# A change to a kernel

A Trainium2 kernel in raw Bass. Each change is traced through the code before it is run; then its result is given, and at the end why.

## The inputs

From the reference program:

~~~python
kernel_name = 'mk_gnn_resnorm_d1_gnn_r8_63f9d4'
_drawn_inputs = setup_inputs
def setup_inputs(seed: int=0):
    np.random.seed(seed)
    _w = jnp.asarray
    def _rec_inputs():
        import jax
        import jax.numpy as jnp
        _gk = jax.random.key(seed)
        x = -0.000202 + 1 * jax.random.normal(jax.random.fold_in(_gk, 1), (6250, 128), jnp.float32)
        src = jax.random.randint(jax.random.fold_in(_gk, 2), (100000,), 0, 6250, jnp.int32)
        dst = jax.random.randint(jax.random.fold_in(_gk, 3), (100000,), 0, 6250, jnp.int32)
        _o = jnp.argsort(dst, stable=True)
        src = src[_o]
        dst = dst[_o]
        edge_attr_128 = -8.16379e-05 + 0.999858 * jax.random.normal(jax.random.fold_in(_gk, 12), (100000, 128), jnp.float32)
        return (x, src, dst, edge_attr_128)
    x, src, dst, edge_attr_128 = _rec_inputs()
    def _L0_gnn_setup():
        import jax, jax.numpy as jnp
        import numpy as np
        N_NODES = 6250
        N_EDGES = 100000
        D_IN = 128
        N_HEADS = 8
        D_OUT = 16
        key = jax.random.key(seed)
        ks = jax.random.split(key, 10)
        HD = N_HEADS * D_OUT
        nfeat = jax.random.normal(ks[0], (N_NODES, D_IN), dtype=jnp.float32)
        efeat = jax.random.normal(ks[1], (N_EDGES, D_IN), dtype=jnp.float32)
        src = jax.random.randint(ks[2], (N_EDGES,), 0, N_NODES, dtype=jnp.int32)
        dst = jax.random.randint(ks[3], (N_EDGES,), 0, N_NODES, dtype=jnp.int32)
        W_fc = jax.random.normal(ks[4], (D_IN, HD), dtype=jnp.float32) * 0.05
        attn_l = jax.random.normal(ks[5], (N_HEADS, D_OUT), dtype=jnp.float32) * 0.05
        attn_r = jax.random.normal(ks[6], (N_HEADS, D_OUT), dtype=jnp.float32) * 0.05
        bias = jnp.zeros((HD,), dtype=jnp.float32)
        W_e = jax.random.normal(ks[7], (D_IN, HD), dtype=jnp.float32) * 0.05
        b_e = jnp.zeros((HD,), dtype=jnp.float32)
        return {'nfeat': nfeat, 'efeat': efeat, 'src': src, 'dst': dst, 'W_fc': W_fc, 'attn_l': attn_l, 'attn_r': attn_r, 'bias': bias, 'W_e': W_e, 'b_e': b_e}
    _L0_gnn_all = _L0_gnn_setup()
    _L0_gnn_in = {k: v for k, v in _L0_gnn_all.items() if k in ('W_fc', 'attn_l', 'attn_r', 'bias', 'W_e', 'b_e')}
    del _L0_gnn_all
    return {'x': x, 'src': src, 'dst': dst, 'edge_attr_128': edge_attr_128, 'L0_gnn_W_fc': _L0_gnn_in['W_fc'], 'L0_gnn_attn_l': _L0_gnn_in['attn_l'], 'L0_gnn_attn_r': _L0_gnn_in['attn_r'], 'L0_gnn_bias': _L0_gnn_in['bias'], 'L0_gnn_W_e': _L0_gnn_in['W_e'], 'L0_gnn_b_e': _L0_gnn_in['b_e']}
def setup_inputs(seed=0):
    import zlib
    import numpy as np
    out = dict(_drawn_inputs(seed))
    spreads = {'L0_gnn_bias': (0.0, 0.1), 'L0_gnn_b_e': (0.0, 0.1)}
    factors = {'L0_gnn_attn_l': 3.013, 'L0_gnn_attn_r': 8.0}
    for name, (base, spread) in spreads.items():
        noise = np.random.default_rng([zlib.crc32(name.encode()), seed]).standard_normal(out[name].shape)
        drawn = base * np.exp(spread * noise) if base else spread * noise
        out[name] = jnp.asarray(drawn.astype(out[name].dtype))
    for name, factor in factors.items():
        out[name] = (out[name] * factor).astype(out[name].dtype)
    return out
~~~

## The kernel

This version passes the check below. Parts that the changes do not touch are left out, as marked.

~~~python
import numpy as np
import concourse.bass as bass
from concourse import mybir
from contextlib import ExitStack
F32 = mybir.dt.float32
I32 = mybir.dt.int32
BF16 = mybir.dt.bfloat16
ENG = mybir.EngineType
ALU = mybir.AluOpType
ACT = mybir.ActivationFunctionType
AX = mybir.AxisListType
P = 128
BIG = float(2.0 ** 100)
DEN_FLOOR = 1e-30
LN_EPS = 1e-5
SLOPE = 0.2
def top(v):
    return v.bitcast(BF16)[..., 1::2]
class Chain:
    def __init__(self, eng, sem, base):
        self.eng, self.sem, self.base, self.n = eng, sem, base, 0
    def done(self, ins):
        ins.then_inc(self.sem, 1)
        self.n += 1
    def after(self):
        self.eng.wait_ge(self.sem, self.base + self.n)
def gat_layer(nc, x, src, dst, ef, w_fc, attn_l, attn_r, bias, w_e, b_e, out):
    N, D = x.shape
    H, DH = attn_l.shape
    EPAD = src.shape[0]
    ET = EPAD // P
    NT = -(-N // P)
    TAIL = N - (NT - 1) * P
    MC = 16
    COLS = ET + NT + (-(ET + NT)) % MC
    NM = COLS // MC
    NB = -(-COLS // P)
    CP = NB * P
    KD = NT
    RING = 3
    Q = 4
    QC = MC // Q
    ONE, HF, EX, ROW = D, D + 1, 2 * D + 1, 2 * D + 1 + H
    RS = ROW + 1
    TW = D + H
    WC = D + 2 * H
    assert NM == 1 + RING * ((NM - 1) // RING) and MC * H == P
    XC = 4
    NXC = (NT - 1) // XC
    assert NXC % 2 == 0 and NXC * XC == NT - 1
    EB = 7
    NEB = NT // EB
    assert NEB * EB == NT
    with ExitStack() as ctx:
        def sb(name, shape, dt=F32):
            return ctx.enter_context(nc.sbuf_tensor(name, shape, dt))
        def sem(name):
            return ctx.enter_context(nc.semaphore(name))
        ctx.enter_context(nc.allow_non_contiguous_dma(reason="small tables, and one column of dst"))
        node_table = nc.dram_tensor("node_table", (N, TW), F32, kind="Internal").ap()
        tk_dram = nc.dram_tensor("tk_dram", (2, CP), I32, kind="Internal").ap()
        acc = sb("acc", [P, (NT + 1) * RS])
        rows = sb("rows", [P, RING, MC, RS])
        S = sb("S", [P, RING, MC, P])
        Sb = sb("Sb", [P, RING, MC, P], BF16)
        ST = sb("ST", [P, MC, P], BF16)
        er_tab = sb("er_tab", [P, (NT + 1) * H])
        er_rest = sb("er_rest", [P, 2, (NT + 1) * H])
        er3 = sb("er3", [P, (NT + 1) * 3 * H], BF16)
# ... lines 70 to 74 left out
        lastT = sb("lastT", [P, CP])
        startT = sb("startT", [P, CP])
        srcT = sb("srcT", [P, CP], I32)
        kmask = sb("kmask", [P, 3, CP])
        ktab = sb("ktab", [1, CP], I32)
        ttab = sb("ttab", [1, CP], I32)
        src_now = sb("src_now", [P, RING, MC], I32)
        start_rep = sb("start_rep", [P, MC, H])
        el_now = sb("el_now", [P, MC, H])
        startS = sb("startS", [P, P])
        runmax = sb("runmax", [P, P])
        V = sb("V", [P, MC, 3, H + 1])
        absent = sb("absent", [P, MC])
# ... lines 88 to 92 left out
        MH = MH3[:, 0, :, :]
# ... lines 94 to 114 left out
        def piece(n, width=W7):
            return flat[:, n * W7:n * W7 + width]
# ... lines 117 to 123 left out
        stb = piece(7)
        cmp_t = piece(8)
        first_i = piece(9)[0:1, :].bitcast(I32)
        tile_i = piece(10)[0:1, :].bitcast(I32)
        first_s = piece(11)[0:1, :]
        krow = flat[0:1, 12 * W7:12 * W7 + CP]
        kmrow = acc[0:1, 0:3 * CP].rearrange("p (a c) -> p a c", a=3)
        sid_i = sb("sid_i", [P, NB], I32)
        sid = sb("sid", [P, NB])
        tcnt = sb("tcnt", [P, NB])
        kcol = sb("kcol", [P, NB])
        k128 = sb("k128", [P, NB])
        t_i = sb("t_i", [P, NB], I32)
        k_i = sb("k_i", [P, NB], I32)
        def bank(name):
            return ctx.enter_context(nc.psum_tensor(name, [P, 512], F32))
        ps_main = [bank("ps_main0"), bank("ps_main1")]
        ps_st = [bank("ps_st0"), bank("ps_st1")]
        ps_x = bank("ps_x")
        ps_f = bank("ps_f")
        ps_e = bank("ps_e")
        ps_t = bank("ps_t")
        el_t, start_t = ps_x[:, 0:P], ps_x[:, P:2 * P]
# ... lines 147 to 156 left out
        s_pre = sem("s_pre")
# ... lines 158 to 162 left out
        s_init = sem("s_init")
        s_idx, s_tick = sem("s_idx"), sem("s_tick")
        s_g = [sem(f"s_g{r}") for r in range(RING)]
        s_ef = [sem(f"s_ef{r}") for r in range(RING)]
        s_prep, s_S, s_Sf = sem("s_prep"), sem("s_S"), sem("s_Sf")
        s_stp, s_st = sem("s_stp"), sem("s_st")
        s_ere, s_ers = sem("s_ere"), sem("s_ers")
        s_elc = sem("s_elc")
        s_elt, s_starts, s_run, s_rune = sem("s_elt"), sem("s_starts"), sem("s_run"), sem("s_rune")
        s_V, s_mu, s_MH, s_mxe = sem("s_V"), sem("s_mu"), sem("s_MH"), sem("s_mxe")
        s_fd, s_fac, s_zd, s_ex, s_prod = sem("s_fd"), sem("s_fac"), sem("s_zd"), sem("s_ex"), sem("s_prod")
        s_soft = sem("s_soft")
        s_mm, s_fl = sem("s_mm"), sem("s_fl")
        s_lx, s_ep = sem("s_lx"), sem("s_ep")
# ... lines 177 to 179 left out
        def fin(n):
            return flat[:, n * EB * D:(n + 1) * EB * D].rearrange("p (k d) -> p k d", d=D)
# ... lines 182 to 184 left out
        def small(n):
            return sm[:, n * EB:(n + 1) * EB]
        den_f = flat[:, 6 * EB * D + 128:6 * EB * D + 128 + EB * H].rearrange("p (k h) -> p k h", h=H)
        rden_f = flat[:, 6 * EB * D + 256:6 * EB * D + 256 + EB * H].rearrange("p (k h) -> p k h", h=H)
        def columns(engine, table, m, n, most):
            return nc.values_load_multi_w_load_instructions(table[0:1, bass.ds(m * MC, n)], engines=(engine,),
                                                            min_val=0, max_val=most)[1]
        G16 = MC * 16
        @block.sync
        def _(sp):
# ... lines 195 to 198 left out
            def load_x(c, h):
                sp.dma_start(xin[:, h, :, :],
                             x[bass.ds(c * (XC * P), XC * P), :].rearrange("(k p) d -> p k d", p=P)).then_inc(s_x[h], 16)
            def store_table(c, h):
                sp.wait_ge(s_er, (c + 1) * 2)
                sp.dma_start(node_table[bass.ds(c * (XC * P), XC * P), :].rearrange("(k p) w -> p k w", p=P),
                             stage[:, h, :, :]).then_inc(s_tab[h], 16)
# ... lines 206 to 224 left out
            sp.dma_start(ttab[:, :], tk_dram[0:1, :]).then_inc(s_tkr, 16)
            sp.dma_start(ktab[:, :], tk_dram[1:2, :]).then_inc(s_tkr, 16)
            sp.wait_ge(s_tkr, 32)
            sp.wait_ge(s_init, 1)
            def load_ef(m, r, first):
                ts = columns(ENG.SP, ttab, m, MC, ET - 1)
                for q in range(Q):
                    if not first:
                        sp.wait_ge(s_mm, (m - RING) * MC + (q + 1) * QC)
                    for c in range(q * QC, (q + 1) * QC):
                        sp.dma_start(rows[:, r, c, 0:D], ef[bass.ds(ts[c] * P, P), :]).then_inc(s_ef[r], 16)
            for m in range(RING + 1):
                load_ef(m, m % RING, m < RING)
# ... lines 238 to 240 left out
            def load_fin(b, whole):
                for buf, table in ((x_f, x), (hf_f, node_table)):
                    if whole:
                        sp.dma_start(buf[:, :, :], table[bass.ds(b * (EB * P), EB * P), 0:D]
                                     .rearrange("(k p) d -> p k d", p=P)).then_inc(s_lx, 16)
                    else:
                        sp.dma_start(buf[:, 0:EB - 1, :], table[b * EB * P:(NT - 1) * P, 0:D]
                                     .rearrange("(k p) d -> p k d", p=P)).then_inc(s_lx, 16)
                        sp.dma_start(buf[0:TAIL, EB - 1, :], table[(NT - 1) * P:N, 0:D]).then_inc(s_lx, 16)
            sp.wait_ge(s_fl, COLS + 2)
            load_fin(0, True)
            def store_fin(b):
                sp.wait_ge(s_o, b + 1)
                sp.dma_start(out[bass.ds(b * (EB * P), EB * P), :].rearrange("(k p) d -> p k d", p=P),
                             o_f[:, :, :]).then_inc(s_out, 16)
            with sp.Fori(0, NEB - 2) as b:
# ... lines 257 to 266 left out
        def _(pool):
# ... lines 268 to 271 left out
            nc.gpsimd.iota(iota_row[:, :], [[1, P]], base=0, channel_multiplier=0,
                           allow_small_or_imprecise_dtypes=True).then_inc(s_iota, 1)
            nc.gpsimd.iota(tile_i[:, :], [[1, CP]], base=0, channel_multiplier=0).then_inc(s_iota, 1)
            nc.gpsimd.iota(sid_i[:, :], [[P, NB]], base=0, channel_multiplier=1).then_inc(s_iota, 1)
            pool.wait_ge(s_ti, 1)
            for b in range(NB):
                for table, into, s in ((dst, dcol_i, s_dg), (src, scol_i, s_sg)):
                    nc.gpsimd.indirect_dma_start(
                        out=into[:, b, :], out_offset=None, in_=table.rearrange("(t e) -> t e", e=P),
                        in_offset=bass.IndirectOffsetOnAxis(ap=t_i[:, b:b + 1], axis=0)).then_inc(s, 16)
            pool.wait_ge(s_ttc, 4 * NB)
            pool.wait_ge(s_init, 1)
            pool.wait_ge(s_tab[0], (NXC // 2 + 1) * 16)
            pool.wait_ge(s_tab[1], (NXC // 2) * 16)
            def gather(m, r, first):
                for q in range(Q):
                    if not first:
                        pool.wait_ge(s_mm, (m - RING) * MC + (q + 1) * QC)
                        pool.sem_inc(s_tick, 1)
                    if q == 0:
# ... lines 292 to 304 left out
        def _(pe):
# ... lines 306 to 308 left out
            def project(c, h, tiles):
                for a in range(tiles):
                    last = nc.tensor.transpose(ps_st[h][:, a * P:(a + 1) * P], xin[:, h, a, :], ident[:, :])
                    last.then_inc(s_xt, 1)
                pe.wait_ge(s_xtc, c + 1)
                for a in range(tiles):
                    if a % 2 == 0:
                        pe.wait_ge(s_hfc, c * 2 + a // 2 + 1)
                    o = ps_main[a // 2][:, (a % 2) * WC:(a % 2) * WC + WC]
                    nc.tensor.matmul(o, xT[:, h, a, :], w_sb[:, 0:WC], start=True, stop=True).then_inc(s_hf, 1)
            with pe.Fori(0, NXC // 2) as i:
                for h in range(2):
# ... lines 321 to 326 left out
            nc.tensor.matmul(ps_f[:, 0:ET // 2], ones_row[:, :], first_s[:, ET // 2:2 * (ET // 2)],
                             start=True, stop=True).then_inc(s_stbc, 1)
            pe.wait_ge(s_cols, 1)
            n = 0
            for b in range(NB):
                for table in (dloc, lastc, startc, scol):
                    if n >= 1:
                        pe.wait_ge(s_ttc, n)
                    nc.tensor.transpose(ps_t[:, 0:P], table[:, b, :], ident[:, :]).then_inc(s_tt, 1)
                    n += 1
            pe.wait_ge(s_kmr, 1)
            half = CP // 2
            for a in range(3):
                for j in range(2):
# ... lines 341 to 343 left out
                    nc.tensor.matmul(ps_main[n % 2][:, 0:half], ones_row[:, :], kmrow[:, a, j * half:(j + 1) * half],
                                     start=True, stop=True).then_inc(s_km, 1)
            pe.wait_ge(s_init, 1)
            def exact(o, one_hot, parts):
                for s, part in enumerate(parts):
                    last = nc.tensor.matmul(o, one_hot, part, start=s == 0, stop=s == 2)
                return last
            def prepare(m, r):
                ks = columns(ENG.PE, ktab, m, MC, KD)
                pe.wait_ge(s_S, m + 1)
                for h in range(2):
                    pe.wait_ge(s_st, m * 2 + h + 1)
                    for a in range(MC // 2):
                        last = nc.tensor.transpose(ps_st[h][:, :].bitcast(BF16)[:, a * P:(a + 1) * P],
                                                   Sb[:, r, h * (MC // 2) + a, :], ident_b[:, :])
                    last.then_inc(s_stp, 1)
                pe.wait_ge(s_st, m * 2 + 4)
                pe.wait_ge(s_ers, m + 1)
                for c in range(MC):
                    last = exact(er_e[:, c * H:(c + 1) * H], ST[:, c, :],
                                 [er3[:, bass.ds(ks[c] * (3 * H) + s * H, H)] for s in range(3)])
                last.then_inc(s_ere, 1)
            def slot(u, r, rm, round_m, chain, main):
                if main:
                    main_q(u - 1, rm, round_m, 0)
                if chain:
                    pe.wait_ge(s_prep, u * 3 + 3)
                    nc.tensor.transpose(start_t, start_rep[:, :, :].rearrange("p c h -> p (c h)"), ident[:, :])
                    pe.wait_ge(s_elc, u + 1)
                    nc.tensor.transpose(el_t, el_now[:, :, :].rearrange("p c h -> p (c h)"), ident[:, :]).then_inc(s_elt, 1)
                if main:
                    main_q(u - 1, rm, round_m, 1)
                if chain:
                    pe.wait_ge(s_run, u + 1)
                    nc.tensor.transpose(run_e, runmax[:, :], ident[:, :]).then_inc(s_rune, 1)
                if main:
                    main_q(u - 1, rm, round_m, 2)
                if chain:
                    pe.wait_ge(s_V, u + 1)
                    for c in range(MC):
                        last = exact(mu[:, c * (H + 1):(c + 1) * (H + 1)], Sb[:, r, c, :],
                                     [top(V[:, c, s, :]) for s in range(3)])
                    last.then_inc(s_mu, 1)
                if main:
                    main_q(u - 1, rm, round_m, 3)
                if chain:
                    pe.wait_ge(s_MH, u + 1)
                    for c in range(MC):
                        last = exact(mx_e[:, c * H:(c + 1) * H], ST[:, c, :],
                                     [top(MH3[:, s, :, :])[:, :, c] for s in range(3)])
                    last.then_inc(s_mxe, 1)
                    prepare(u + 1, (r + 1) % RING)
            def main_q(m, r, round_m, q):
                if q == 0:
                    pe.wait_ge(s_ef[r], round_m)
                    pe.wait_ge(s_Sf, m + 1)
                pe.wait_ge(s_prod, m * Q + q + 1)
                for c in range(q * QC, (q + 1) * QC):
                    pe.wait_ge(s_fl, m * MC + c + 1)
                    last = nc.tensor.matmul(ps_main[c % 2][:, 0:ROW], S[:, r, c, :], rows[:, r, c, 0:ROW],
                                            start=True, stop=True)
                    last.then_inc(s_mm, 1)
            prepare(0, 0)
            slot(0, 0, None, None, True, False)
            with pe.Fori(0, (NM - 1) // RING) as i:
                for j in range(RING):
                    slot(i * RING + (1 + j), (1 + j) % RING, j, i * G16 + G16, True, True)
            slot(NM, None, (NM - 1) % RING, ((NM - 1) // RING + 1) * G16, False, True)
            pe.wait_ge(s_bias, 48)
            def edge_part(b):
                pe.wait_ge(s_es, b + 1)
                for a in range(EB):
                    nc.tensor.transpose(ps_st[a // 4][:, (a % 4) * P:(a % 4 + 1) * P], es_f[:, a, :],
                                        ident[:, :]).then_inc(s_est, 1)
                pe.wait_ge(s_estc, 2 * b + 2)
                for a in range(EB):
                    nc.tensor.matmul(ps_main[a // 4][:, (a % 4) * P:(a % 4 + 1) * P], esT_f[:, a, :], we_sb[:, :],
                                     start=True, stop=True).then_inc(s_he, 1)
            with pe.Fori(0, NEB) as b:
                edge_part(b)
        @block.scalar
        def _(act):
            def table_rows(c, h, tiles):
                act.wait_ge(s_xt, c * XC + tiles)
                nc.scalar.activation(xT[:, h, 0:tiles, :].rearrange("p k d -> p (k d)"),
                                     ps_st[h][:, 0:tiles * P], ACT.Copy).then_inc(s_xtc, 1)
            with act.Fori(0, NXC // 2) as i:
                for h in range(2):
# ... lines 432 to 434 left out
            for b in range(NB):
                for table in (dlocT, lastT, startT, srcT):
                    act.wait_ge(s_tt, n + 1)
                    nc.scalar.activation(table[:, b * P:(b + 1) * P], ps_t[:, 0:P], ACT.Copy).then_inc(s_ttc, 1)
                    n += 1
            half = CP // 2
            for a in range(3):
                for j in range(2):
                    n = a * 2 + j
                    act.wait_ge(s_km, n + 1)
                    nc.scalar.activation(kmask[:, a, j * half:(j + 1) * half], ps_main[n % 2][:, 0:half],
                                         ACT.Copy).then_inc(s_kmc, 1)
            act.sem_inc(s_st, 2)
            act.sem_inc(s_ers, 1)
            def prepare(m):
                act.wait_ge(s_mxe, m + 1)
                for h in range(2):
                    act.wait_ge(s_stp, m * 2 + h + 1)
                    nc.scalar.activation(ST[:, h * (MC // 2):(h + 1) * (MC // 2), :].rearrange("p c n -> p (c n)"),
                                         ps_st[h][:, :].bitcast(BF16), ACT.Copy).then_inc(s_st, 1)
                act.wait_ge(s_ere, m + 1)
                act.wait_ge(s_zd, m + 1)
                nc.scalar.activation(erS[:, :], er_e, ACT.Copy).then_inc(s_ers, 1)
            def softmax(m, r, round_g):
                act.wait_ge(s_g[r], round_g)
                nc.scalar.activation(el_now[:, :, :], rows[:, r, :, EX:ROW], ACT.Copy).then_inc(s_elc, 1)
                act.wait_ge(s_elt, m + 1)
                nc.scalar.activation(startS[:, :], start_t, ACT.Copy).then_inc(s_starts, 1)
                act.wait_ge(s_fd, m + 1)
                nc.scalar.activation(fac[:, :], fd[:, :], ACT.Exp).then_inc(s_fac, 1)
                act.wait_ge(s_zd, m + 2)
                nc.scalar.activation(rows[:, r, :, EX:ROW], zd[:, :].rearrange("p (c h) -> p c h", h=H),
                                     ACT.Exp).then_inc(s_ex, 1)
            def widen(m, r):
                act.wait_ge(s_S, m + 1)
                nc.scalar.activation(S[:, r, :, :], Sb[:, r, :, :], ACT.Copy).then_inc(s_Sf, 1)
            act.sem_inc(s_mxe, 1)
            widen(0, 0)
            prepare(0)
            softmax(0, 0, G16)
            widen(1, 1)
            prepare(1)
            with act.Fori(0, (NM - 1) // RING) as i:
                for j in range(RING):
                    softmax(i * RING + (1 + j), (1 + j) % RING, i * G16 + (1 + (1 + j) // RING) * G16)
                    widen(i * RING + (2 + j), (2 + j) % RING)
                    prepare(i * RING + (2 + j))
            def last_stage(b):
                for a, tiles in ((0, 4), (1, EB - 4)):
                    act.wait_ge(s_est, b * EB + (4 if a == 0 else EB))
                    nc.scalar.activation(esT_f[:, 4 * a:4 * a + tiles, :].rearrange("p k d -> p (k d)"),
                                         ps_st[a][:, 0:tiles * P], ACT.Copy).then_inc(s_estc, 1)
                act.wait_ge(s_sq, b + 1)
                nc.scalar.activation(t_f[:, :, :], o_f[:, :, :], ACT.Square).then_inc(s_var, 1)
                act.wait_ge(s_std, b + 1)
                nc.scalar.activation(small(7), small(6), ACT.Sqrt).then_inc(s_rt, 1)
            with act.Fori(0, NEB) as b:
                last_stage(b)
        @block.vector
        def _(dve):
# ... lines 495 to 500 left out
            nc.vector.tensor_reduce(w_sb[:, D:WC].rearrange("p (a h) -> p a h", h=H),
                                    wa[:, :, :].rearrange("p a (h d) -> p a h d", d=DH),
                                    AX.X, ALU.add).then_inc(s_wcat, 1)
            dve.wait_ge(s_first, 16)
            dve.wait_ge(s_iota, 3)
            pre.done(nc.vector.tensor_single_scalar(first_i[:, 0:ET], first_i[:, 0:ET], P.bit_length() - 1,
                                                    ALU.arith_shift_right))
            pre.after()
            nc.vector.tensor_tensor(first_s[:, 0:ET], first_i[:, 0:ET], tile_i[:, 0:ET], ALU.add).then_inc(s_stb, 1)
            pre.done(nc.vector.tensor_copy(sid[:, :], sid_i[:, :]))
            pre.done(nc.vector.memset(er_tab[:, NT * H:(NT + 1) * H], 0.0))
            dve.sem_inc(s_hfc, 2)
            def results(c, h, tiles):
                for g in range(-(-tiles // 2)):
                    k = min(2, tiles - 2 * g)
                    dve.wait_ge(s_hf, c * XC + 2 * g + k)
                    v = ps_main[g][:, 0:k * WC].rearrange("p (k w) -> p k w", w=WC)
                    nc.vector.tensor_copy(stage[:, h, 2 * g:2 * g + k, :], v[:, :, 0:TW]).then_inc(s_er, 1)
                    nc.vector.tensor_scalar(er_tab[:, bass.ds((c * XC + 2 * g) * H, k * H)]
                                            .rearrange("p (k h) -> p k h", h=H), v[:, :, TW:WC], 1.0, None,
                                            ALU.mult).then_inc(s_hfc, 1)
# ... lines 522 to 536 left out
            pre.after()
            for s, part in enumerate((er_tab[:, :], er_rest[:, 0, :], er_rest[:, 1, :])):
                pre.done(nc.vector.tensor_copy(er3[:, :].rearrange("p (k s h) -> p k s h", s=3, h=H)[:, :, s, :],
                                               top(part).rearrange("p (k h) -> p k h", h=H)))
            dve.wait_ge(s_id, 1)
            pre.done(nc.vector.tensor_copy(ident_b[:, :], ident[:, :]))
            dve.wait_ge(s_stbc, 1)
            for j, p_ in enumerate((ps_x, ps_f)):
                pre.done(nc.vector.tensor_copy(stb[:, j * (ET // 2):(j + 1) * (ET // 2)], p_[:, 0:ET // 2]))
            for b in range(NB):
                pre.after()
                pre.done(nc.vector.tensor_scalar(cmp_t[:, 1:ET], stb[:, 1:ET], sid[:, b:b + 1], None, ALU.is_le))
                pre.after()
# ... lines 550 to 583 left out
            pre.after()
            by_macro = kmrow.rearrange("p a (m c) -> p a m c", c=MC)
            pre.done(nc.vector.memset(by_macro[:, 1, :, 0:1], -BIG))
            pre.done(nc.vector.memset(by_macro[:, 2, :, MC - 1:MC], -BIG))
            pre.after()
            dve.sem_inc(s_kmr, 1)
            dve.wait_ge(s_ttc, 4 * NB)
            dve.wait_ge(s_kmc, 6)
            dve.wait_ge(s_tab[0], (NXC // 2 + 1) * 16)
            dve.wait_ge(s_tab[1], NXC // 2 * 16)
            pre.done(nc.vector.memset(acc[:, :], 0.0))
            pre.done(nc.vector.memset(rows[:, :, :, ONE:ONE + 1], 1.0))
            pre.done(nc.vector.memset(carry[:, :], -BIG))
            pre.after()
            dve.sem_inc(s_init, 1)
            dve.sem_inc(s_fl, 2)
            dve.sem_inc(s_zd, 1)
            def masks(m):
                cols = bass.ds(m * MC, MC)
                for rep_, table in ((kf_rep, kmask[:, 1, cols]), (kb_rep, kmask[:, 2, cols])):
                    nc.vector.tensor_scalar(rep_[:, :, :], table.unsqueeze(1).to_broadcast([P, H, MC]), 1.0, None,
                                            ALU.mult).then_inc(s_prep, 1)
                nc.vector.tensor_scalar(start_rep[:, :, :], startT[:, cols].unsqueeze(2).to_broadcast([P, MC, H]), 1.0,
                                        None, ALU.mult).then_inc(s_prep, 1)
            def build(m, r):
                cols = bass.ds(m * MC, MC)
                nc.vector.tensor_tensor(Sb[:, r, :, :], iota_row[:, :].unsqueeze(1).to_broadcast([P, MC, P]),
                                        dlocT[:, cols].unsqueeze(2).to_broadcast([P, MC, P]),
                                        ALU.is_equal).then_inc(s_S, 1)
            def add_in(m, q, ks):
                for c in range(q * QC, (q + 1) * QC):
                    dve.wait_ge(s_mm, m * MC + (c + 1))
                    dve.wait_ge(s_fl, m * MC + (c + 2))
                    a = acc[:, bass.ds(ks[c] * RS, ROW)]
                    nc.vector.tensor_tensor(a, a, ps_main[c % 2][:, 0:ROW], ALU.add).then_inc(s_fl, 1)
            SOFT = 20
            def slot(u, r, chain, main):
                ks = columns(ENG.DVE, ktab, u - 1, MC + 1, KD) if main and chain else \
                    columns(ENG.DVE, ktab, u - (1 if main else 0), MC, KD)
                k0 = ks[-1] if main else ks[0]
                if main:
                    add_in(u - 1, 0, ks)
                if chain:
                    cols = bass.ds(u * MC, MC)
                    soft = Chain(dve, s_soft, u * SOFT)
                    dve.wait_ge(s_starts, u + 1)
                    nc.vector.tensor_tensor_scan(runmax[:, :], startS[:, :], el_t, -BIG, ALU.add, ALU.max).then_inc(s_run, 1)
                if main:
                    add_in(u - 1, 1, ks)
                if chain:
                    last = lastT[:, cols].unsqueeze(2)
                    dve.wait_ge(s_rune, u + 1)
                    soft.done(nc.vector.tensor_tensor(V[:, :, 0, 0:H], run_e.rearrange("p (c h) -> p c h", h=H),
                                                      last.to_broadcast([P, MC, H]), ALU.mult))
                    soft.done(nc.vector.tensor_scalar(V[:, :, 0, H:H + 1], last, 1.0, None, ALU.mult))
                    soft.after()
                    soft.done(nc.vector.tensor_tensor(V[:, :, 1, :], V[:, :, 0, :], top(V[:, :, 0, :]), ALU.subtract))
                    soft.after()
                    nc.vector.tensor_tensor(V[:, :, 2, :], V[:, :, 1, :], top(V[:, :, 1, :]), ALU.subtract).then_inc(s_V, 1)
                    build(u + 1, (r + 1) % RING)
                if main:
                    add_in(u - 1, 2, ks)
                if chain:
                    er_k0 = er_tab[:, bass.ds(k0 * H, H)]
                    mu_v = mu.rearrange("p (c w) -> p c w", w=H + 1)
                    dve.wait_ge(s_mu, u + 1)
                    soft.done(nc.vector.tensor_scalar(absent[:, :], mu_v[:, :, H:H + 1].rearrange("p c o -> p (c o)"),
                                                      BIG, -BIG, ALU.mult, ALU.add))
# ... lines 652 to 670 left out
                    nc.vector.tensor_tensor(MH3[:, 2, :, :], MH3[:, 1, :, :], top(MH3[:, 1, :, :]),
                                            ALU.subtract).then_inc(s_MH, 1)
                    soft.done(nc.vector.tensor_copy(carry[:, :], MH[:, :, MC - 1]))
                    soft.done(nc.vector.tensor_tensor(fz[:, 0, :], m_old[:, :], er_k0, ALU.add))
                    soft.done(nc.vector.tensor_tensor(fz[:, 1, :], MH[:, :, 0], er_k0, ALU.add))
                    soft.after()
                    soft.done(nc.vector.scalar_tensor_tensor(out=fl[:, :, :], in0=fz[:, :, :], scalar=SLOPE, in1=fz[:, :, :],
                                                             op0=ALU.mult, op1=ALU.max))
                    soft.after()
                    nc.vector.tensor_tensor(fd[:, :], fl[:, 0, :], fl[:, 1, :], ALU.subtract).then_inc(s_fd, 1)
                if main:
                    add_in(u - 1, 3, ks)
                if chain:
                    dve.wait_ge(s_mxe, u + 2)
                    dve.wait_ge(s_ers, u + 2)
                    soft.done(nc.vector.tensor_tensor(zz[:, 0, :].rearrange("p (c h) -> p c h", h=H), rows[:, r, :, EX:ROW],
                                                      erS[:, :].rearrange("p (c h) -> p c h", h=H), ALU.add))
                    soft.done(nc.vector.tensor_tensor(zz[:, 1, :], mx_e, erS[:, :], ALU.add))
# ... lines 689 to 693 left out
                    soft.after()
                    nc.vector.tensor_scalar(zd[:, :], zl[:, 0, :], 0.0, None, ALU.min).then_inc(s_zd, 1)
                if chain:
                    masks(u + 1)
                    dve.wait_ge(s_fac, u + 1)
                    if main:
                        dve.wait_ge(s_fl, u * MC + 2)
                    a = acc[:, bass.ds(k0 * RS + HF, D)].rearrange("p (h d) -> p h d", d=DH)
                    soft.done(nc.vector.tensor_tensor(a, a, fac[:, :].unsqueeze(2).to_broadcast([P, H, DH]), ALU.mult))
                    a = acc[:, bass.ds(k0 * RS + EX, H)]
                    soft.done(nc.vector.tensor_tensor(a, a, fac[:, :], ALU.mult))
                    soft.after()
                    dve.wait_ge(s_ex, u + 1)
# ... lines 707 to 713 left out
            build(0, 0)
            slot(0, 0, True, False)
            with dve.Fori(0, (NM - 1) // RING) as i:
                for j in range(RING):
                    slot(i * RING + (1 + j), (1 + j) % RING, True, True)
            slot(NM, None, False, True)
            dve.wait_ge(s_fl, COLS + 2)
            EP = 20
            def rows_of(v):
                return v.unsqueeze(2).to_broadcast([P, EB, D])
            def batch(b, loaded):
                ep = Chain(dve, s_ep, b * EP)
                A = acc[:, bass.ds(b * (EB * RS), EB * RS)].rearrange("p (k w) -> p k w", w=RS)
# ... lines 727 to 774 left out
def kernel(x, src, dst, edge_attr_128, L0_gnn_W_fc, L0_gnn_attn_l, L0_gnn_attn_r, L0_gnn_bias, L0_gnn_W_e, L0_gnn_b_e):
# ... lines 776 to 790 left out
    args = [nc.dram_tensor(k, v.shape, mybir.dt.from_np(v.dtype), kind="ExternalInput").ap() for k, v in arrays.items()]
    out = nc.dram_tensor("out", x.shape, F32, kind="ExternalOutput").ap()
# ... lines 793 to 795 left out
~~~

## The check

Each version is built for the chip and then run in the instruction-level simulator with its race detector on. The run must end, and the outputs must be finite and agree with the reference within bounds. A version can fail by a data race, a semaphore race, a deadlock, NaN or inf, wrong values, a read of memory that it has not written, or a refusal by the build. The simulator fills memory that was never written with NaN and refuses most reads of bytes that still belong to an earlier tile. The race detector takes semaphore waits and drains, with what follows from them, as order. Queue order serves between TensorE's matmuls and transposes, except in the row-tile case below; on another engine it does not order a compute instruction's write after an earlier compute instruction's read, whatever the distance. It also counts as data races, when nothing orders them, two engines on one PSUM bank and 32-partition quadrant, reads included; two matmuls from different row tiles of one tiling mode into one bank and quadrant; and two Pool instructions in which different Q7 cores both read or both write the same 16 partitions, the cores being counted from each operand's start partition. A wait on an engine's compute instruction covers its earlier compute instructions. Most reads of SBUF or PSUM bytes last written under another tensor's name are refused, padding included.

## Change 1, to the kernel above

~~~diff
--- before.py
+++ after.py
@@ -11,6 +11,7 @@
 AX = mybir.AxisListType
 P = 128
 BIG = float(2.0 ** 100)
+BANK = 512
 DEN_FLOOR = 1e-30
 LN_EPS = 1e-5
 SLOPE = 0.2
@@ -78,6 +79,10 @@
         kmask = sb("kmask", [P, 3, CP])
         ktab = sb("ktab", [1, CP], I32)
         ttab = sb("ttab", [1, CP], I32)
+        btab = sb("btab", [1, CP], I32)
+        wtab = sb("wtab", [1, CP], I32)
+        zeros_b = sb("zeros_b", [P, P], BF16)
+        er_now = sb("er_now", [P, MC, 3 * H], BF16)
         src_now = sb("src_now", [P, RING, MC], I32)
         start_rep = sb("start_rep", [P, MC, H])
         el_now = sb("el_now", [P, MC, H])
@@ -127,6 +132,7 @@
         tile_i = piece(10)[0:1, :].bitcast(I32)
         first_s = piece(11)[0:1, :]
         krow = flat[0:1, 12 * W7:12 * W7 + CP]
+        kmrow_b = acc[0:1, 3 * CP:4 * CP]
         kmrow = acc[0:1, 0:3 * CP].rearrange("p (a c) -> p a c", a=3)
         sid_i = sb("sid_i", [P, NB], I32)
         sid = sb("sid", [P, NB])
@@ -136,8 +142,9 @@
         t_i = sb("t_i", [P, NB], I32)
         k_i = sb("k_i", [P, NB], I32)
         def bank(name):
-            return ctx.enter_context(nc.psum_tensor(name, [P, 512], F32))
-        ps_main = [bank("ps_main0"), bank("ps_main1")]
+            return ctx.enter_context(nc.psum_tensor(name, [P, BANK], F32))
+        ps_pair = ctx.enter_context(nc.psum_tensor("ps_pair", [P, 2 * BANK], F32))
+        ps_main = [ps_pair[:, 0:BANK], ps_pair[:, BANK:2 * BANK]]
         ps_st = [bank("ps_st0"), bank("ps_st1")]
         ps_x = bank("ps_x")
         ps_f = bank("ps_f")
@@ -167,7 +174,7 @@
         s_prep, s_S, s_Sf = sem("s_prep"), sem("s_S"), sem("s_Sf")
         s_stp, s_st = sem("s_stp"), sem("s_st")
         s_ere, s_ers = sem("s_ere"), sem("s_ers")
-        s_elc = sem("s_elc")
+        s_elc, s_ern = sem("s_elc"), sem("s_ern")
         s_elt, s_starts, s_run, s_rune = sem("s_elt"), sem("s_starts"), sem("s_run"), sem("s_rune")
         s_V, s_mu, s_MH, s_mxe = sem("s_V"), sem("s_mu"), sem("s_MH"), sem("s_mxe")
         s_fd, s_fac, s_zd, s_ex, s_prod = sem("s_fd"), sem("s_fac"), sem("s_zd"), sem("s_ex"), sem("s_prod")
@@ -247,7 +254,7 @@
                         sp.dma_start(buf[:, 0:EB - 1, :], table[b * EB * P:(NT - 1) * P, 0:D]
                                      .rearrange("(k p) d -> p k d", p=P)).then_inc(s_lx, 16)
                         sp.dma_start(buf[0:TAIL, EB - 1, :], table[(NT - 1) * P:N, 0:D]).then_inc(s_lx, 16)
-            sp.wait_ge(s_fl, COLS + 2)
+            sp.wait_ge(s_fl, COLS + 1)
             load_fin(0, True)
             def store_fin(b):
                 sp.wait_ge(s_o, b + 1)
@@ -349,7 +356,6 @@
                     last = nc.tensor.matmul(o, one_hot, part, start=s == 0, stop=s == 2)
                 return last
             def prepare(m, r):
-                ks = columns(ENG.PE, ktab, m, MC, KD)
                 pe.wait_ge(s_S, m + 1)
                 for h in range(2):
                     pe.wait_ge(s_st, m * 2 + h + 1)
@@ -359,25 +365,29 @@
                     last.then_inc(s_stp, 1)
                 pe.wait_ge(s_st, m * 2 + 4)
                 pe.wait_ge(s_ers, m + 1)
+                pe.wait_ge(s_ern, m * MC + MC)
                 for c in range(MC):
                     last = exact(er_e[:, c * H:(c + 1) * H], ST[:, c, :],
-                                 [er3[:, bass.ds(ks[c] * (3 * H) + s * H, H)] for s in range(3)])
+                                 [er_now[:, c, s * H:(s + 1) * H] for s in range(3)])
                 last.then_inc(s_ere, 1)
             def slot(u, r, rm, round_m, chain, main):
                 if main:
-                    main_q(u - 1, rm, round_m, 0)
+                    banks = columns(ENG.PE, btab, u - 1, MC, 1)
+                    wide = columns(ENG.PE, wtab, u - 1, 1, KD)[0]
+                if main:
+                    main_q(u - 1, rm, round_m, 0, banks, wide)
                 if chain:
                     pe.wait_ge(s_prep, u * 3 + 3)
                     nc.tensor.transpose(start_t, start_rep[:, :, :].rearrange("p c h -> p (c h)"), ident[:, :])
                     pe.wait_ge(s_elc, u + 1)
                     nc.tensor.transpose(el_t, el_now[:, :, :].rearrange("p c h -> p (c h)"), ident[:, :]).then_inc(s_elt, 1)
                 if main:
-                    main_q(u - 1, rm, round_m, 1)
+                    main_q(u - 1, rm, round_m, 1, banks, wide)
                 if chain:
                     pe.wait_ge(s_run, u + 1)
                     nc.tensor.transpose(run_e, runmax[:, :], ident[:, :]).then_inc(s_rune, 1)
                 if main:
-                    main_q(u - 1, rm, round_m, 2)
+                    main_q(u - 1, rm, round_m, 2, banks, wide)
                 if chain:
                     pe.wait_ge(s_V, u + 1)
                     for c in range(MC):
@@ -385,7 +395,7 @@
                                      [top(V[:, c, s, :]) for s in range(3)])
                     last.then_inc(s_mu, 1)
                 if main:
-                    main_q(u - 1, rm, round_m, 3)
+                    main_q(u - 1, rm, round_m, 3, banks, wide)
                 if chain:
                     pe.wait_ge(s_MH, u + 1)
                     for c in range(MC):
@@ -393,16 +403,30 @@
                                      [top(MH3[:, s, :, :])[:, :, c] for s in range(3)])
                     last.then_inc(s_mxe, 1)
                     prepare(u + 1, (r + 1) % RING)
-            def main_q(m, r, round_m, q):
+            def main_q(m, r, round_m, q, banks, wide):
                 if q == 0:
                     pe.wait_ge(s_ef[r], round_m)
                     pe.wait_ge(s_Sf, m + 1)
+                    pe.wait_ge(s_fl, m * MC + 1)
                 pe.wait_ge(s_prod, m * Q + q + 1)
-                for c in range(q * QC, (q + 1) * QC):
-                    pe.wait_ge(s_fl, m * MC + c + 1)
-                    last = nc.tensor.matmul(ps_main[c % 2][:, 0:ROW], S[:, r, c, :], rows[:, r, c, 0:ROW],
-                                            start=True, stop=True)
-                    last.then_inc(s_mm, 1)
+                cs = range(q * QC, (q + 1) * QC)
+                with pe.If(wide < 2):
+                    for c in cs:
+                        if c == 0:
+                            nc.tensor.matmul(ps_main[1][:, 0:ROW], zeros_b[:, :], Sb[:, r, 0:3, :]
+                                             .rearrange("p c n -> p (c n)")[:, 0:ROW], start=True, stop=False,
+                                             skip_group_check=True)
+                            o = ps_main[0][:, 0:ROW]
+                        else:
+                            o = ps_pair[:, bass.ds(banks[c] * BANK, ROW)]
+                        nc.tensor.matmul(o, S[:, r, c, :], rows[:, r, c, 0:ROW], start=c == 0, stop=True,
+                                         skip_group_check=True).then_inc(s_mm, 1)
+                with pe.Else():
+                    for c in cs:
+                        if c > 0:
+                            pe.wait_ge(s_fl, m * MC + (c + 1))
+                        nc.tensor.matmul(ps_main[0][:, 0:ROW], S[:, r, c, :], rows[:, r, c, 0:ROW],
+                                         start=True, stop=True, skip_group_check=True).then_inc(s_mm, 1)
             prepare(0, 0)
             slot(0, 0, None, None, True, False)
             with pe.Fori(0, (NM - 1) // RING) as i:
@@ -444,6 +468,7 @@
                     act.wait_ge(s_km, n + 1)
                     nc.scalar.activation(kmask[:, a, j * half:(j + 1) * half], ps_main[n % 2][:, 0:half],
                                          ACT.Copy).then_inc(s_kmc, 1)
+            act.wait_ge(s_init, 1)
             act.sem_inc(s_st, 2)
             act.sem_inc(s_ers, 1)
             def prepare(m):
@@ -455,6 +480,10 @@
                 act.wait_ge(s_ere, m + 1)
                 act.wait_ge(s_zd, m + 1)
                 nc.scalar.activation(erS[:, :], er_e, ACT.Copy).then_inc(s_ers, 1)
+            def stage_er(m):
+                ks = columns(ENG.Activation, ktab, m, MC, KD)
+                for c in range(MC):
+                    nc.scalar.activation(er_now[:, c, :], er3[:, bass.ds(ks[c] * (3 * H), 3 * H)], ACT.Copy).then_inc(s_ern, 1)
             def softmax(m, r, round_g):
                 act.wait_ge(s_g[r], round_g)
                 nc.scalar.activation(el_now[:, :, :], rows[:, r, :, EX:ROW], ACT.Copy).then_inc(s_elc, 1)
@@ -470,14 +499,17 @@
                 nc.scalar.activation(S[:, r, :, :], Sb[:, r, :, :], ACT.Copy).then_inc(s_Sf, 1)
             act.sem_inc(s_mxe, 1)
             widen(0, 0)
+            stage_er(0)
             prepare(0)
             softmax(0, 0, G16)
             widen(1, 1)
+            stage_er(1)
             prepare(1)
             with act.Fori(0, (NM - 1) // RING) as i:
                 for j in range(RING):
                     softmax(i * RING + (1 + j), (1 + j) % RING, i * G16 + (1 + (1 + j) // RING) * G16)
                     widen(i * RING + (2 + j), (2 + j) % RING)
+                    stage_er(i * RING + (2 + j))
                     prepare(i * RING + (2 + j))
             def last_stage(b):
                 for a, tiles in ((0, 4), (1, EB - 4)):
@@ -540,6 +572,7 @@
                                                top(part).rearrange("p (k h) -> p k h", h=H)))
             dve.wait_ge(s_id, 1)
             pre.done(nc.vector.tensor_copy(ident_b[:, :], ident[:, :]))
+            pre.done(nc.vector.memset(zeros_b[:, :], 0.0))
             dve.wait_ge(s_stbc, 1)
             for j, p_ in enumerate((ps_x, ps_f)):
                 pre.done(nc.vector.tensor_copy(stb[:, j * (ET // 2):(j + 1) * (ET // 2)], p_[:, 0:ET // 2]))
@@ -587,6 +620,14 @@
             pre.done(nc.vector.memset(by_macro[:, 2, :, MC - 1:MC], -BIG))
             pre.after()
             dve.sem_inc(s_kmr, 1)
+            k_mac = krow.rearrange("p (m c) -> p m c", c=MC)
+            b_mac = kmrow_b.rearrange("p (m c) -> p m c", c=MC)
+            k_first = k_mac[:, :, 0:1].to_broadcast([1, CP // MC, MC])
+            pre.done(nc.vector.tensor_tensor(b_mac, k_mac, k_first, ALU.subtract))
+            pre.after()
+            pre.done(nc.vector.tensor_copy(wtab[:, :].rearrange("p (m c) -> p m c", c=MC),
+                                           b_mac[:, :, MC - 1:MC].to_broadcast([1, CP // MC, MC])))
+            pre.done(nc.vector.tensor_scalar(btab[:, :], kmrow_b, 1.0, None, ALU.min))
             dve.wait_ge(s_ttc, 4 * NB)
             dve.wait_ge(s_kmc, 6)
             dve.wait_ge(s_tab[0], (NXC // 2 + 1) * 16)
@@ -596,7 +637,7 @@
             pre.done(nc.vector.memset(carry[:, :], -BIG))
             pre.after()
             dve.sem_inc(s_init, 1)
-            dve.sem_inc(s_fl, 2)
+            dve.sem_inc(s_fl, 1)
             dve.sem_inc(s_zd, 1)
             def masks(m):
                 cols = bass.ds(m * MC, MC)
@@ -610,26 +651,30 @@
                 nc.vector.tensor_tensor(Sb[:, r, :, :], iota_row[:, :].unsqueeze(1).to_broadcast([P, MC, P]),
                                         dlocT[:, cols].unsqueeze(2).to_broadcast([P, MC, P]),
                                         ALU.is_equal).then_inc(s_S, 1)
-            def add_in(m, q, ks):
-                for c in range(q * QC, (q + 1) * QC):
-                    dve.wait_ge(s_mm, m * MC + (c + 1))
-                    dve.wait_ge(s_fl, m * MC + (c + 2))
-                    a = acc[:, bass.ds(ks[c] * RS, ROW)]
-                    nc.vector.tensor_tensor(a, a, ps_main[c % 2][:, 0:ROW], ALU.add).then_inc(s_fl, 1)
+            def add_in(m, ks):
+                def add(k, bank_):
+                    a = acc[:, bass.ds(k * RS, ROW)]
+                    return nc.vector.tensor_tensor(a, a, ps_main[bank_][:, 0:ROW], ALU.add)
+                with dve.If(ks[MC - 1] - ks[0] < 2):
+                    dve.wait_ge(s_mm, m * MC + MC)
+                    add(ks[0], 0).then_inc(s_fl, MC // 2)
+                    dve.wait_ge(s_fl, m * MC + (MC // 2 + 1))
+                    add(ks[MC - 1], 1).then_inc(s_fl, MC // 2)
+                with dve.Else():
+                    for c in range(MC):
+                        dve.wait_ge(s_mm, m * MC + (c + 1))
+                        dve.wait_ge(s_fl, m * MC + (c + 1))
+                        add(ks[c], 0).then_inc(s_fl, 1)
             SOFT = 20
             def slot(u, r, chain, main):
                 ks = columns(ENG.DVE, ktab, u - 1, MC + 1, KD) if main and chain else \
                     columns(ENG.DVE, ktab, u - (1 if main else 0), MC, KD)
                 k0 = ks[-1] if main else ks[0]
-                if main:
-                    add_in(u - 1, 0, ks)
                 if chain:
                     cols = bass.ds(u * MC, MC)
                     soft = Chain(dve, s_soft, u * SOFT)
                     dve.wait_ge(s_starts, u + 1)
                     nc.vector.tensor_tensor_scan(runmax[:, :], startS[:, :], el_t, -BIG, ALU.add, ALU.max).then_inc(s_run, 1)
-                if main:
-                    add_in(u - 1, 1, ks)
                 if chain:
                     last = lastT[:, cols].unsqueeze(2)
                     dve.wait_ge(s_rune, u + 1)
@@ -641,8 +686,6 @@
                     soft.after()
                     nc.vector.tensor_tensor(V[:, :, 2, :], V[:, :, 1, :], top(V[:, :, 1, :]), ALU.subtract).then_inc(s_V, 1)
                     build(u + 1, (r + 1) % RING)
-                if main:
-                    add_in(u - 1, 2, ks)
                 if chain:
                     er_k0 = er_tab[:, bass.ds(k0 * H, H)]
                     mu_v = mu.rearrange("p (c w) -> p c w", w=H + 1)
@@ -679,7 +722,7 @@
                     soft.after()
                     nc.vector.tensor_tensor(fd[:, :], fl[:, 0, :], fl[:, 1, :], ALU.subtract).then_inc(s_fd, 1)
                 if main:
-                    add_in(u - 1, 3, ks)
+                    add_in(u - 1, ks)
                 if chain:
                     dve.wait_ge(s_mxe, u + 2)
                     dve.wait_ge(s_ers, u + 2)
@@ -697,7 +740,7 @@
                     masks(u + 1)
                     dve.wait_ge(s_fac, u + 1)
                     if main:
-                        dve.wait_ge(s_fl, u * MC + 2)
+                        dve.wait_ge(s_fl, u * MC + 1)
                     a = acc[:, bass.ds(k0 * RS + HF, D)].rearrange("p (h d) -> p h d", d=DH)
                     soft.done(nc.vector.tensor_tensor(a, a, fac[:, :].unsqueeze(2).to_broadcast([P, H, DH]), ALU.mult))
                     a = acc[:, bass.ds(k0 * RS + EX, H)]
@@ -717,7 +760,7 @@
                 for j in range(RING):
                     slot(i * RING + (1 + j), (1 + j) % RING, True, True)
             slot(NM, None, False, True)
-            dve.wait_ge(s_fl, COLS + 2)
+            dve.wait_ge(s_fl, COLS + 1)
             EP = 20
             def rows_of(v):
                 return v.unsqueeze(2).to_broadcast([P, EB, D])
~~~

### Trace

1. The diff in order.
- `BANK = 512` is new.
- New SBUF: `btab`, `wtab` [1, CP] I32, `zeros_b` [P, P] BF16, `er_now` [P, 16, 24] BF16.
- `kmrow_b` is a view of `acc` row 0, columns 3*CP to 4*CP.
- `ps_main` becomes the two halves of `ps_pair` (two banks).
- Semaphore `s_ern` is new. The `s_fl` base goes from 2 to 1 in SP and DVE.
- PE `prepare` reads `er_now` and waits `s_ern`.
- PE `slot` loads `banks` and `wide`. `main_q` gets If/Else, accumulating in two banks or using bank 0 per column.
- ACT waits `s_init` before its credits, and `stage_er` copies er3 pieces.
- DVE sets `zeros_b` and computes `kmrow_b`, `wtab`, `btab`.
- DVE `add_in` becomes one call per slot, after `fd`, with If/Else.

2. Sizes. With N = 6250, NT = 49. The assertion that NM is 1 mod 3 and 100000 edges fit ET = 782: 782 + 49 = 831, COLS = 832, NM = 52 = 1 + 3*17, NB = 7, CP = 896. H = 8, ROW = 265, RS = 266, so `acc` has 50*266 = 13300 columns. `kmrow_b` covers 2688 to 3583, inside `acc`. `ps_pair` is 4 KiB per partition; with ps_st0, ps_st1, ps_x, ps_f, ps_e and ps_t that is eight banks, as before. New SBUF is 3584 + 3584 + 256 + 768 = 8192 bytes per partition; the total cannot be formed, as declarations are left out.

3. Accumulation. For m with `wide < 2`, c = 0 first runs a zero matmul with start=True into bank 1, then a matmul with start=True into bank 0. Both write columns 0:265 on all 128 partitions, so the has_written bits are set there. Columns 1 to 15 run with start=False into bank 0 or 1. Does a start clear the other bank? The Trainium skill's PSUM page limits the trn2 zero region to the output's own 2 KiB bank. The sums stand, and a uniform macro adds bank 1's zeros to the same tile.

4. Operands of the zero matmul. `Sb[:, r, 0:3, :]` flattens to 384 columns, cut to 265, bf16 on both sides. Sb of m was awaited through `s_S` in `prepare(m)`. Its next writer is `build(m + 3)`, in DVE slot m+2 after `wait_ge(s_rune, m + 3)`; that transpose follows the zero matmul of slot m+1 on PE. Closed. `zeros_b` is written before `pre.after()` and `sem_inc(s_init, 1)`, which PE awaits.

5. `er_now`. ACT writes sixteen copies for m; PE waits `s_ern` at m*16 + 16. The next `stage_er(m+1)` comes after `prepare(m)`, whose `act.wait_ge(s_ere, m + 1)` covers PE's reads. er3 is complete at `s_init`, which ACT now awaits. Does that wait make a cycle? DVE needs `s_ttc` 28 and `s_kmc` 6 before s_init, and ACT issues both before its new wait. No cycle. The landing of ktab rests on `s_init` for ACT as it did for PE; where `s_tkr` feeds into it is not printed.

6. `s_fl` counting. Start 1. m = 0: PE waits 1, DVE adds 8, waits 9, adds 8, reaching 17. m = 1: PE waits 17. Middle m = 25: waits 401 and leaves 417. Last m = 51: waits 817 and leaves 833 = COLS + 1, matching SP and DVE. The rescale in slot u waits u*16 + 1. The Else branch also adds 16. Bank reads wait `s_mm` m*16 + 16, and the next main group waits for `s_fl`, so PE and DVE do not meet on a bank.

7. The Else branch. Could it stall? For `wide >= 2`, PE in q = 0 at c = 1 waits `s_fl` m*16 + 2. DVE now adds only after `wait_ge(s_starts, u + 1)`, `s_rune` and `s_mu`. s_starts needs `s_elt`, issued by PE after `main_q(..., 0, ...)`. That would be a cycle. Is it entered? A full node tile holds about 2048 edges, some 17 columns, so 16 columns span at most two tiles. The last tile (106 nodes) starts near edge 98304, so its columns start near t + 48 = 815 or 816 and end at 829. The last macro starts at 816: normally k = 48, then padding of at most 49, width at most 1. A cycle here needs a boundary about three deviations away. Possible by the code, improbable with these inputs.

8. Setup on DVE, where `kmrow_b` lives in `acc`. The lines are:
`pre.done(nc.vector.tensor_tensor(b_mac, k_mac, k_first, ALU.subtract))`, then `pre.after()`, then
the `tensor_copy` into `wtab` reading `b_mac`, then
`pre.done(nc.vector.tensor_scalar(btab[:, :], kmrow_b, 1.0, None, ALU.min))`.
The write into `kmrow_b` is ordered before its two reads. `kmrow`, columns 0 to 2687, is still read by PE, but does not overlap.

9. What comes next over those bytes? `pre.done(nc.vector.memset(acc[:, :], 0.0))` writes all of `acc`, row 0 columns 2688 to 3583 included. Between stand waits on `s_ttc`, `s_kmc`, `s_tab[0]` and `s_tab[1]`. Does any imply that the two reads are done? `s_ttc` is ACT's transposed tables. `s_kmc` 6 follows PE's `s_km`, which follows `sem_inc(s_kmr, 1)`, issued by DVE before the `kmrow_b` work. The `s_tab` DMAs follow `s_er`, still earlier. None depends on the btab or wtab instruction.

10. Is there a `pre.after()` between? The next one stands after the memsets of `acc`, ONE and `carry`, so it does not precede the write. Reader and writer share the Vector queue, and under the check that queue does not order a write after an earlier read. The older reads of `kmrow` were covered through `s_kmc`; the new ones in `kmrow_b` are covered by nothing. This happens once, unconditionally, before `s_init`.

11. Remaining places. `btab` and `wtab` reach PE's register loads through `s_init`. Values are 0 or 1 for banks and at most 49 for width where k does not decrease. The second DVE add waits for the first through `s_fl`. Lines of `slot` and `gather` are partly left out, with no bearing on step 9.

12. Weighing. The potential cycle of step 7 needs unusual data and lies in the main loop. The unordered overwrite of `kmrow_b` by the `acc` memset is met on every schedule, in setup, before any macro runs. The forecast is a data race reported on `acc`.

Verdict before the run: it fails with a data race (chance of passing: 5 in 100).

### Result

The version failed with a data race.

~~~text
RaceCondition: Single-core race (core 0)
WRITE(acc) without proper synchronization with prior op READ(acc) which is DVE instruction #105, but this WRITE is only synchronized with DVE instructions through #103.
Prior Instruction I-6709 : DVE TensorScalarPtr out=[dt.int32@btab_set:[[896, 1], [1, 896]]] in=[dt.float32@acc_set+2688:[[13300, 1], [1, 896]], 1] op0=AluOpType.min reverse0=False op1=AluOpType.bypass reverse1=False apply_transpose=False is_tensor_scalar_addr=False is_scalar_tensor_tensor=False is_tensor_tensor_scan=False negate_second_output=False  update:S[s_pre]++1
Current Instruction I-6714 : DVE Memset wait:S[s_tab1]>=96 out=[dt.float32@acc_set:[[13300, 128], [1, 13300]]] mode=Const constant=0  update:S[s_pre]++1
~~~

## Trying a fix

Steps 9 and 10 found it: I-6709, DVE #105, is the `btab` read of `acc` from column 2688; I-6714 is `memset(acc[:, :], 0.0)`, ordered only through #103, the subtract. A `pre.after()` following both reads, #104 and #105, supplies the missing order.

~~~diff
--- before.py
+++ after.py
@@ -629,4 +629,5 @@
                                            b_mac[:, :, MC - 1:MC].to_broadcast([1, CP // MC, MC])))
             pre.done(nc.vector.tensor_scalar(btab[:, :], kmrow_b, 1.0, None, ALU.min))
+            pre.after()
             dve.wait_ge(s_ttc, 4 * NB)
             dve.wait_ge(s_kmc, 6)
~~~

The wait on `s_pre` counts both table instructions, so the memset of `acc` follows their reads. It waits only for earlier Vector work, so it adds no cycle, and no count or space changes. The main loop had not run and may hide a second fault. Its `s_fl` counts and bank order hold on recount; the Else branch's cycle needs a macro three tiles wide, improbable with these inputs. Chance of passing: 84 in 100.

The patched version passed the check.

The pass confirms that what was missing was an order between the two table reads and the `acc` memset; the patched version was not run on a chip. The patch cures the fault, and the change stays whole. The pass does not show the `Else` branch safe: in slots with `chain` and `main` true, its cycle stays in the code and is the other place to mend.

## Why change 1 failed

The deciding rule is the check's: off TensorE, queue order does not order a compute instruction's write after an earlier compute instruction's read, whatever the distance.

In the earlier kernel, by its printed lines, `acc` held only `kmrow` here: the `pre.after()` before `sem_inc(s_kmr, 1)` closed the DVE accesses, and the wait on `s_kmc` closed PE's reads.

Chip harm is unclear: the Trainium skill's VectorE page describes a pipeline flush between instructions and measures stale reads after writes, a different hazard from a write after a read, and neither version was run on a chip.

The trace in hindsight. The forecast was right, by the reported cause. Steps 9 and 10 decided it.

Step 7 is false where it says of the last macro "A cycle here needs a boundary about three deviations away". Macro 51 is added in `slot(NM, None, False, True)`: with `chain` false, DVE goes to `add_in` without waiting on `s_starts`, `s_rune` or `s_mu`, so no boundary there makes the cycle. The cycle of the `Else` branch is real for macros 0 to 50 if one spans three tiles. The patched version keeps that code; its pass indicates that the path was not met with these inputs.

The counts recomputed agree: 13300 columns, 8192 new bytes, `s_fl` 1 to 833. ET = 782 and the landing of `ktab` rested on left-out lines.

To carry over. When scratch is placed in a buffer that a later setup memset clears, check that waits order every reader, not just the last writer, before the memset, even on the same Vector queue.
